# A change to a kernel

A Trainium2 kernel in raw Bass. Each change is traced through the code before it is run; then its result is given, and at the end why.

## The inputs

The reference program's inputs, by name, type and shape:

~~~text
L0_attn_input_states: float32 [2, 512, 512]
L0_attn_in_proj_w: float32 [18560, 512]
L0_attn_conv_w: float32 [10240, 1, 4]
L0_attn_conv_b: float32 [10240]
L0_attn_dt_bias: float32 [128]
L0_attn_A_log: float32 [128]
L0_attn_D: float32 [128]
L0_attn_norm_w: float32 [8192]
L0_attn_out_w: float32 [512, 8192]
L0_ffn_w1: float32 [1376, 512]
L0_ffn_w3: float32 [1376, 512]
L0_ffn_w2: float32 [512, 1376]
L0_ffn_lora_A1: float32 [16, 512]
L0_ffn_lora_B1: float32 [1376, 16]
L0_ffn_lora_A3: float32 [16, 512]
L0_ffn_lora_B3: float32 [1376, 16]
L0_ffn_lora_A2: float32 [16, 1376]
L0_ffn_lora_B2: float32 [512, 16]
~~~

## The kernel

This version passes the check below. Parts that the changes do not touch are left out, as marked.

~~~python
from contextlib import ExitStack
import concourse.bass as bass
from concourse import mybir
F32 = mybir.dt.float32
F32R = mybir.dt.float32r
ALU = mybir.AluOpType
ACT = mybir.ActivationFunctionType
P = 128
BATCH, SEQ, HID = 2, 512, 512
TOK = BATCH * SEQ
KT = HID // P
HEADS, HDIM, GROUPS = 128, 64, 8
GH = HEADS // GROUPS
GCH = GH * HDIM
CT = GCH // P
INTER = HEADS * HDIM
CHUNKS = TOK // P
SC = SEQ // P
# ... lines 19 to 30 left out
SQ = 32
QUADS = P // SQ
# ... lines 33 to 36 left out
TILE_ORDER = [t for s in SLOT_TILES for t in s]
TILES = len(TILE_ORDER)
# ... lines 39 to 52 left out
KINDS = 3
# ... lines 54 to 57 left out
STACK = 3 * 2 * RANK
# ... lines 59 to 79 left out
ACT_CDEC = (8, 15)
def some(n):
    return not isinstance(n, int) or n > 0
def up_part(i):
    return i // UP_TILES, i % UP_TILES // 2, i % 2
def rows_of(m):
    return P if m < FT - 1 else FLAST
def build(nc, x_in, wp_in, ow_in, wdt_in, par_in, dt_bias_in, a_log_in,
          w1_in, w3_in, w2_in, la_in, lb_in, l2_in, out):
    rows_dram = nc.dram_tensor("cum_scratch", (CHUNKS, HEADS, P), F32, kind="Internal").ap()
    ecum_dram = nc.dram_tensor("ecum_scratch", (CHUNKS, 2, HEADS // 2, P), F32, kind="Internal").ap()
    cols_dram = nc.dram_tensor("cols_scratch", (GROUPS, BATCH, P, UNIT_COLS), F32, kind="Internal").ap()
    xt_dram = nc.dram_tensor("xt_scratch", (2, P, GCH), F32, kind="Internal").ap()
    cdec_dram = nc.dram_tensor("cdec_scratch", (BATCH, GROUPS, GH * SC), F32, kind="Internal").ap()
    with ExitStack() as ctx:
        def sb(name, shape, dt=F32):
            return ctx.enter_context(nc.sbuf_tensor(name, shape, dt))
        def sem(name):
            return ctx.enter_context(nc.semaphore(name))
        x_h, x_l = sb("x_h", [P, KT, TOK], F32R), sb("x_l", [P, KT, TOK], F32R)
        acc = sb("acc", [P, CHUNKS, HID])
        ident, ones = sb("ident", [P, P]), sb("ones", [P, 1])
        ident_r = sb("ident_r", [P, P], F32R)
        minus_half, eps = sb("minus_half", [P, 1]), sb("eps", [P, 1])
        cdecT = sb("cdecT", [P, CHUNKS])
# ... lines 105 to 113 left out
        def under(name, shape):
            with nc.sbuf_tensor(name, shape, F32) as t:
                return t
        sgT = under("sgT", [P, BATCH, CT, SEQ])
        sgT_r = sc("sgT_r", [P, BATCH, CT, SEQ], F32R)
        x_ch = under("x_ch", [P, BATCH, CT, SEQ])
        x_chr = sc("x_chr", [P, BATCH, CT, SEQ], F32R)
        ow_h = sc("ow_h", [P, CT, HID], F32R)
        ow_raw = under("ow_raw", [P, CT, HID])
        ow_l = sc("ow_l", [P, CT, HID], F32R)
        w_h = sc("w_h", [P, WRING, PIECE], F32R)
        w_raw = under("w_raw", [P, WRING, PIECE])
        w_l = sc("w_l", [P, WRING, PIECE], F32R)
        bcT = under("bcT", [P, BATCH, 2, SEQ])
        bcTr = sc("bcTr", [P, BATCH, 2, SEQ], F32R)
        decay = sc("decay", [P, GH, P])
        ec_sq = under("ec_sq", [P, QUADS, CT, SQ])
        ec = sc("ec", [P, CT, P])
        xdt = sc("xdt", [P, GCH])
# ... lines 133 to 144 stand in the diff
        cdec = sc("cdec", [P, BATCH, GH, SC])
        par = sc("par", [P, BATCH, NPAR])
        scan_ctx.close()
        ffn_ctx = ctx
        def fb(name, shape, dt=F32):
            return ffn_ctx.enter_context(nc.sbuf_tensor(name, shape, dt))
        hidden_0a, hidden_1a = fb("hidden_0a", [P, CT, SEQ]), fb("hidden_1a", [P, CT, SEQ])
        hidden_0b = fb("hidden_0b", [P, FT - CT, SEQ])
        lbT = fb("lbT", [P, FFN], F32R)
# ... lines 154 to 162 left out
        w2_raw = under("w2_raw", [P, W2RING, 512])
# ... lines 164 to 198 left out
        colsT = [t[:, h * 512:(h + 1) * 512] for t in (xw, state) for h in range(2)]
# ... lines 200 to 206 left out
        MIDDLE = (GROUPS - 1) * CHUNKS + SC - 1
        def total_of(K):
            return xt[1][:, 0:1] if K == MIDDLE else cbb[:, 2 * P:2 * P + 1]
# ... lines 210 to 244 left out
        x_l_ready = sem("x_l_ready")
# ... lines 246 to 253 left out
        wl_ready = sem("wl_ready")
        owh_ready = sem("owh_ready")
        owl_ready = sem("owl_ready")
        pj_done = sem("pj_done")
        tap0_ready = sem("tap0_ready")
        tap_step = sem("tap_step")
        conv_ready = sem("conv_ready")
        silu_done = sem("silu_done")
        gate_done = sem("gate_done")
        early_gates = sem("early_gates")
        tx_done = sem("tx_done")
        x_turned = sem("x_turned")
        x_stored = [sem(f"x_stored{n}") for n in range(2)]
        x_fetched = sem("x_fetched")
        mt_done = sem("mt_done")
        in_done = sem("in_done")
        st_done = sem("st_done")
        out_done = sem("out_done")
        ss_done = sem("ss_done")
        decay_seen = sem("decay_seen")
        mask_ready = sem("mask_ready")
        exp_ready = sem("exp_ready")
        s_ready = sem("s_ready")
        xdt_ready = sem("xdt_ready")
        xw_ready = sem("xw_ready")
# ... lines 279 to 325 left out
        def tile_no(u, i):
            return u * TILES + i
# ... lines 328 to 342 left out
        def ahead(g, b, i, lead):
            gu, bu = following(g, b)
            if i + lead < TILES:
                return gu, bu, i + lead
            gu, bu = following(gu, bu)
            return gu, bu, i + lead - TILES
        def ahead_is(last, b, i, lead):
            return not last or (b == 0 and i + lead < TILES)
        def slot(last, k):
            b, c = k // SC, k % SC
            return [] if last and b == 1 else [FIRST_TILE[c] + n for n in range(len(SLOT_TILES[c]))]
        def up_no(i):
            return UP_FIRST + i
        def hidden_no(b, m):
            return b * FT + m
        def next_chunk(last, g, k):
            if k + 1 < CHUNKS:
# ... lines 360 to 376 stand in the diff
                sp.dma_start(w_raw[:, i % WRING, :], wp_in[gu, TILE_ORDER.index(tile_at(2 * gu + bu, i))]).then_inc(w_loaded[i % WRING], 16)
            def load_next_w(g, last, b, i):
                if ahead_is(last, b, i, WRING):
                    gu, bu = following(g, b)
                    sp.wait_ge(pj_done, tile_no(2 * gu + bu, i) + 1)
                    load_w(*ahead(g, b, i, WRING))
            def load_ow(g, js):
                if some(g):
                    sp.wait_ge(out_done, g * 2 * CHUNKS - 1 + js[0] // OW_EARLY)
# ... lines 386 to 393 left out
            def load_decay(g, k, q):
                src = rows_dram[k].rearrange("(n h) t -> n (h t)", h=QH)[g * QUARTERS + q]
                sp.dma_start(decay[:, quarter(q), :].rearrange("p h t -> p (h t)"),
                             src.unsqueeze(0).broadcast_to([P, QH * P])).then_inc(decay_loaded[q], 16)
            def load_ec(g, k):
                for a in range(2):
                    src = ecum_dram[k, a].rearrange("(g n) t -> g (n t)", g=GROUPS)[g]
                    sp.dma_start(ec[a * HDIM:(a + 1) * HDIM, :, :].rearrange("p n t -> p (n t)"),
                                 src.unsqueeze(0).broadcast_to([HDIM, CT * P])).then_inc(ec_loaded, 16)
            def store_x(g, k):
                K = g * CHUNKS + k
                sp.wait_ge(x_turned, turned_no(K))
                dst = xt_dram[K % 2].rearrange("(b t) (c f) -> c t b f", b=QUADS, c=QUADS)
                for q in range(QUADS):
                    sp.dma_start(dst[q], x_sq_of(k)[q * SQ:(q + 1) * SQ, :, :, :].rearrange("p b n t -> p b (n t)")
                                 ).then_inc(x_stored[K % 2], 16)
            def fetch_x(g, k):
                K = g * CHUNKS + k
# ... lines 412 to 419 stand in the diff
                             ncumT[:, seq(b)].rearrange("p (c t) -> p c t", c=SC)).then_inc(rows_stored, 16)
            def store_ecum(b):
                for a in range(2):
                    dst = ecum_dram.rearrange("c a m t -> a m c t")[a, :, b * SC:(b + 1) * SC, :]
                    src = ecumT[a:P:2, seq(b)].rearrange("p (c t) -> p c t", c=SC)
                    sp.dma_start(dst, src).then_inc(ecum_stored, 16)
            x_t = x_in.rearrange("(c p) n -> c p n", p=P)
            for c in range(CHUNKS):
                sp.dma_start(acc[:, c, :], x_t[c]).then_inc(x_loaded[c], 16)
# ... lines 429 to 439 left out
            def refill(i):
                sp.wait_ge(pj_done, i + 1)
                load_w(0, (i + WRING) // TILES, (i + WRING) % TILES)
            def store_cols(b, ks):
                for k in ks:
                    n = b * KINDS + k
                    sp.wait_ge(cols_out, n + 1)
                    dst = cols_dram.rearrange("g b p (k n) -> b k p g n", k=KINDS)[b, k]
                    sp.dma_start(dst, colsT[n % 4].rearrange("p (g n) -> p g n", g=GROUPS)).then_inc(cols_stored[n % 4], 16)
# ... lines 449 to 486 left out
            for i in range(15, TILES - 1):
# ... lines 488 to 509 left out
            def last_chunk(k):
                K = LAST * CHUNKS + k
                if k < CHUNKS - 1:
                    fetch_x(LAST, k + 1)
# ... lines 514 to 516 left out
                    if k == SC:
                        sp.wait_ge(x_stored[1], stored_no(K + 1))
                    sp.wait_ge(z_scaled, n_across(LAST, k + 1))
                    load_ec(LAST, k + 1)
                    if k == SC + 1:
                        store_x(LAST, k + 2)
# ... lines 523 to 535 left out
            def body(g, last):
                for k in range(CHUNKS):
# ... lines 538 to 544 left out
                    if c == 0:
                        gu, bu = following(g, b)
                        if some(K):
# ... lines 548 to 550 left out
                    if c < SC - 1:
                        fetch_x(gn, kn)
                    if k == 0:
                        if some(g):
                            load_next_w(g - 1, False, 1, TILES - 1)
                            load_ow(g, range(OW_EARLY, OW_EARLY + 2))
                        else:
                            refill(TILES - 1)
# ... lines 559 to 564 left out
                    if c == 0 and some(K):
                        sp.wait_ge(x_stored[1], stored_no(K + 1))
                    if more and kn % SC > 0:
                        if some(n_across(gn, kn)):
                            sp.wait_ge(z_scaled, n_across(gn, kn))
                        load_ec(gn, kn)
                    if c == 0 and k > 0:
                        load_next_w(g, last, b - 1, TILES - 1)
                    elif c > 0 and tiles:
                        load_next_w(g, last, b, tiles[0] - 1)
                    first = not some(K)
                    if not first:
                        load_next_w(g, last, b, tiles[0])
# ... lines 578 to 584 stand in the diff
                        load_next_w(g, last, b, i)
                    if c == SC - 1:
                        store_x(gn, kn + 1)
                    if k == CHUNKS - 1:
                        load_ow(g + 1, range(OW_EARLY))
                    if last and k == SC - 1:
                        first_up()
            body(0, False)
            for g in range(1, GROUPS - 1):
                body(g, False)
            body(GROUPS - 1, True)
            sp.wait_ge(out_done, 2 * KEND)
# ... lines 597 to 608 left out
        def _(pool):
# ... lines 610 to 633 left out
            def weigh_x(g, k):
                b, c = k // SC, k % SC
                if c == SC - 1:
                    return
                K = g * CHUNKS + k
                pool.wait_ge(xdt_ready, K + 1)
                if not (isinstance(g, int) and K == 0):
                    pool.wait_ge(st_done, n_state(g, k))
                else:
                    pool.wait_ge(cols_stored[0], 32)
# ... lines 644 to 663 stand in the diff
            def square_sum(g, k):
                K = g * CHUNKS + k
                pool.wait_ge(sq_ready, K + 1)
                pool.tensor_tensor(y[:, 0:4, :], y[:, 0:4, :], y[:, 4:8, :], ALU.add).then_inc(sum_step, 1)
                pool.wait_ge(sum_step, 2 * K + 1)
                pool.tensor_tensor(y[:, 0:2, :], y[:, 0:2, :], y[:, 2:4, :], ALU.add).then_inc(sum_step, 1)
                pool.wait_ge(sum_step, 2 * K + 2)
                pool.tensor_tensor(y[:, 0, :], y[:, 0, :], y[:, 1, :], ALU.add).then_inc(sum_ready, 1)
            def inverse_root(g, k):
# ... lines 673 to 680 left out
            for n in range(LEAD + TILES):
                if n == LEAD + TILES - 1:
                    weigh_x(0, 0)
                w_low(0, n // TILES, n % TILES)
# ... lines 685 to 737 left out
            def body(g, last):
                for k in range(CHUNKS):
# ... lines 740 to 766 left out
                    if some(g * CHUNKS + k):
# ... lines 768 to 801 left out
        def _(act):
# ... lines 803 to 806 left out
            def w_high(gu, bu, i):
                s, u = i % WRING, 2 * gu + bu
                act.wait_ge(w_loaded[s], (u * (TILES // WRING) + i // WRING + 1) * 16)
# ... lines 810 to 853 left out
                act.wait_ge(mask_ready, (g * CHUNKS + k) * QUARTERS + q + 1)
                for h in range(q * QH, (q + 1) * QH):
                    last = act.activation(decay[:, h, :], decay[:, h, :], ACT.Exp, bias=cols[:, b, CUM, c, h:h + 1], scale=-1.0)
                last.then_inc(exp_ready, 1)
            def copy_b(g, k):
                K = g * CHUNKS + k
                act.wait_ge(mt_done, K + 1)
                act.activation(b_tok_h[:, :], cbb[:, P:2 * P], ACT.Copy).then_inc(b_tok_ready, 1)
            def xw_high(g, k):
                if k % SC == SC - 1:
                    return
                act.wait_ge(xw_ready, n_state(g, k) + 1)
                act.activation(xw_h[:, :], xw[:, :], ACT.Copy).then_inc(xw_h_ready, 1)
            def gT_high(g, k):
                K, b, c = g * CHUNKS + k, k // SC, k % SC
                act.wait_ge(g_ready, K + 1)
                if some(K):
                    act.wait_ge(out_done, 2 * K)
                act.activation(gT_h[:, :, :], sgT[:, b, :, tok(c)], ACT.Copy).then_inc(gTh_ready, 1)
            def square(g, k):
                K, b, c = g * CHUNKS + k, k // SC, k % SC
                act.wait_ge(g_ready, K + 1)
                if some(K):
                    act.wait_ge(ss_done, K)
                act.activation(y[:, :, :], sgT[:, b, :, tok(c)], ACT.Square, scale=GCH ** -0.5).then_inc(sq_ready, 1)
# ... lines 879 to 913 left out
            for i in range(TILES - 1):
# ... lines 915 to 920 left out
                if i < TILES - 2:
                    w_high(0, (i + LEAD) // TILES, (i + LEAD) % TILES)
# ... lines 923 to 953 left out
            drain(0, 0, TILES - 1)
# ... lines 955 to 990 left out
            def last_chunk(k):
                pairs = LAST_PAIRS[k]
                if k == SC:
# ... lines 994 to 999 left out
                    gate(LAST, 1, TILES - 1)
# ... lines 1001 to 1047 left out
            def body(g, last):
                for k in range(CHUNKS):
# ... lines 1050 to 1092 left out
                    first = not some(g * CHUNKS + k)
                    if first:
# ... lines 1095 to 1100 left out
                    if first:
                        tile(tiles[2:3])
                    copy_b(gn, kn)
                    if k == 0:
                        if not first:
                            ow_high(g, OW_EARLY)
                        ow_high(g, OW_EARLY + 1)
                    if not first:
                        tile(tiles[1:2])
                    exps(gn, kn, 0)
                    if k == 0:
                        if not first:
# ... lines 1113 to 1121 left out
                    if not first:
                        tile(tiles[3:-1])
                    exps(gn, kn, 3)
                    if first:
# ... lines 1126 to 1137 left out
            act.wait_ge(out_done, 2 * KEND)
# ... lines 1139 to 1156 left out
        def _(dve):
# ... lines 1158 to 1176 left out
            def norm_low(k, c):
                dve.wait_ge(x_h_ready, k * CHUNKS + c + 1)
                dve.tensor_tensor(x_l[:, :, tok(c)], norm_bank(k, c)[:, :].rearrange("p (k t) -> p k t", k=KT),
                                  x_h[:, :, tok(c)].bitcast(F32), ALU.subtract).then_inc(x_l_ready, 1)
# ... lines 1181 to 1251 left out
                    dve.scalar_tensor_tensor(out=conv(bu, t)[:, s:], in0=bank_of(u, i)[:, 0:SEQ - s], scalar=w,
                                             in1=conv(bu, t)[:, s:], op0=ALU.mult, op1=ALU.add
                                             ).then_inc(conv_ready if s == TAPS - 1 else tap_step, 1)
            def ow_low(g, j):
                dve.wait_ge(owh_ready, g * CT + j + 1)
                dve.scalar_tensor_tensor(out=ow_l[:, j, :], in0=ow_raw[:, j, :], scalar=par[:, 0, NORM0 + j:NORM0 + j + 1],
                                         in1=ow_h[:, j, :].bitcast(F32), op0=ALU.mult, op1=ALU.subtract).then_inc(owl_ready, 1)
            def scale_x(g, k):
                K, b, c = g * CHUNKS + k, k // SC, k % SC
# ... lines 1261 to 1267 stand in the diff
                    dve.wait_ge(in_done, K * QUARTERS)
                    if (k - 1) % SC < SC - 1:
                        dve.wait_ge(xw_ready, n_state(*((g, k) if k else (g - 1, CHUNKS))))
                if on_pe(K):
                    for h in range(2):
                        last = dve.tensor_tensor(per_head(xdt[:, half(h)]), per_head(xt[h][:, :]),
# ... lines 1274 to 1280 stand in the diff
                    by = dts[:, a, :].unsqueeze(2).unsqueeze(3).broadcast_to([P, CT, QUADS // 2, SQ])
                    last = dve.tensor_tensor(xd[:, a, :, :, :], xs[:, a, :, :, :], by, ALU.mult)
                last.then_inc(xdt_ready, 1)
# ... lines 1284 to 1289 stand in the diff
                    dve.wait_ge(st_done, n_state(g, k - 2))
                if c == SC - 1:
                    dve.wait_ge(st_done, n_state(g, k - 1))
                dve.transpose(x_sq_of(k).rearrange("p b n t -> p n b t"), x_ch[:, b, :, tok(c)]).then_inc(x_turned, 1)
            def scores(g, k, q):
                K = g * CHUNKS + k
                if q == 0:
                    dve.wait_ge(b_tok_ready, K + 1)
                    dve.tensor_tensor(b_tok_l[:, :], cbb[:, P:2 * P], b_tok_h[:, :].bitcast(F32), ALU.subtract).then_inc(b_low_ready, 1)
                dve.wait_ge(exp_ready, K * QUARTERS + q + 1)
                d = decay[:, quarter(q), :]
                dve.tensor_tensor(d, d, cbb[:, 0:P].unsqueeze(1).broadcast_to([P, QH, P]), ALU.mult).then_inc(s_ready, 1)
# ... lines 1302 to 1320 left out
            def gated(g, k):
                K, b, c = g * CHUNKS + k, k // SC, k % SC
                if c == 0:
                    dve.wait_ge(gate_done, gate_no(2 * g + b, CT))
                    if K == 0:
                        dve.wait_ge(early_gates, EARLY_GATES // 2)
                dve.wait_ge(y_ready, K + 1)
                for h in range(2):
                    s = sgT[:, b, h * 4:h * 4 + 4, tok(c)]
                    dve.tensor_tensor(s, yb[h][:, :].rearrange("p (n t) -> p n t", n=4), s, ALU.mult
                                      ).then_inc(g_ready if h else g_half, 1)
# ... lines 1332 to 1339 left out
            def add_state(g, k):
                c = k % SC
                if c == SC - 1:
                    return
                dve.wait_ge(st_done, n_state(g, k) + 1)
                if c > 0:
                    dve.wait_ge(state_faded, n_fade(g, k) + 1)
                if isinstance(g, int) and g == 0 and k == 0:
                    dve.wait_ge(cols_stored[2], 16)
                    dve.wait_ge(cols_stored[3], 16)
                for h in range(2):
                    if c > 0:
                        last = dve.tensor_tensor(state[:, half(h)], state[:, half(h)], xt[h][:, :], ALU.add)
                    else:
                        last = dve.tensor_copy(state[:, half(h)], xt[h][:, :])
                last.then_inc(state_ready, 1)
            def mean_square(g, k):
                K = g * CHUNKS + k
                dve.wait_ge(ss_done, K + 1)
                dve.tensor_scalar(mean_sq[:, :], total_of(K), EPS, None, ALU.add).then_inc(mean_ready, 1)
            def accumulate(g, k):
                K = g * CHUNKS + k
                dve.wait_ge(out_done, 2 * K + 2)
                dve.wait_ge(rstd_ready, K + 1)
                dve.scalar_tensor_tensor(out=acc[:, k, :], in0=ob[:, :], scalar=rstd[:, 0:1], in1=acc[:, k, :],
                                         op0=ALU.mult, op1=ALU.add).then_inc(acc_ready, 1)
            def copy_cols(b):
                for k in range(KINDS):
# ... lines 1368 to 1372 left out
                    dst = colsT[m % 4].rearrange("p (g c h) -> p g c h", g=GROUPS, c=SC)
                    dve.tensor_copy(dst, src).then_inc(cols_out, 1)
            for i in range(TILES):
# ... lines 1376 to 1390 left out
            for q in range(QUARTERS):
                scores(0, 0, q)
# ... lines 1393 to 1420 left out
                dve.tensor_tensor(w2_full[m], w2_full[m], (cbb, ob)[m % 2][0:r, :], ALU.add).then_inc(merged, 1)
            def hid_low(m):
                r = rows_of(m)
                dve.wait_ge(hid_h_ready, m + 1)
                for b in range(BATCH):
                    last = dve.tensor_tensor(hid_l[0:r, m % FHID, seq(b)], hidden[b][m][0:r, :],
                                             hid_h[0:r, m % FHID, seq(b)].bitcast(F32), ALU.subtract)
                last.then_inc(hid_l_ready, 1)
            def last_chunk(k):
# ... lines 1430 to 1438 stand in the diff
                    lb_low()
                    low_low(0)
                    for q in range(QUARTERS):
                        scores(LAST, k + 1, q)
                    gate_up(pairs[0])
                    return
                gate_up(pairs[0] - 1)
                fade(LAST, k)
                add_skip(LAST, k)
                add_state(LAST, k)
                mean_square(LAST, k - 1)
                gated(LAST, k)
                if k == SC + 1:
                    turn_x(LAST, k + 2)
                if k < CHUNKS - 1:
                    scale_x(LAST, k + 1)
                accumulate(LAST, k - 1)
# ... lines 1456 to 1460 left out
                if k < CHUNKS - 1:
                    for q in range(QUARTERS):
                        scores(LAST, k + 1, q)
                    gate_up(pairs[1])
                    norm_low(1, k - 1)
                else:
# ... lines 1467 to 1469 left out
                    mean_square(LAST, k)
                    accumulate(LAST, k)
# ... lines 1472 to 1475 left out
            def body(g, last):
                for k in range(CHUNKS):
# ... lines 1478 to 1486 left out
                        last_chunk(k)
                        continue
                    late = last and c == SC - 1
                    before = (g, k - 1) if k else (g - 1, CHUNKS - 1)
                    first = not some(g * CHUNKS + k)
                    if late:
                        norm_apply(1, 0)
                        norm_apply(1, 1)
# ... lines 1495 to 1504 stand in the diff
                        gated(g, k)
                    if c == 1:
                        turn_x(g, k + 2)
                    if c == SC - 1:
                        turn_x(gn, kn + 2)
                    if late:
                        norm_low(1, 0)
                        norm_low(1, 1)
                        accumulate(*before)
                        turn_x(gn, kn + 1)
# ... lines 1515 to 1517 left out
                        for q in range(QUARTERS):
                            scores(gn, kn, q)
                        mean_square(g, k)
                        norm_low(1, 2)
                        accumulate(g, k)
                        norm_moments(1, c)
                        continue
                    taps_of(tiles[:1])
# ... lines 1526 to 1536 stand in the diff
                        if first:
                            fade(gn, kn)
                    if last and c == SC - 2:
                        norm_moments(1, 0)
                        norm_moments(1, 1)
                    taps_of(tiles[1:2])
                    if k == 0 and not first:
# ... lines 1544 to 1550 stand in the diff
                    if k == 0:
                        scale_across(gn, kn)
                        for j in range(OW_EARLY + 2, CT):
                            ow_low(g, j)
                        scores(gn, kn, 0)
                        scores(gn, kn, 1)
                    scores(gn, kn, 2)
                    if k == 0:
                        scores(gn, kn, 3)
                    taps_of(tiles[3:-1])
                    if k > 0:
                        scores(gn, kn, 3)
# ... lines 1563 to 1579 left out
        def _(pe):
            def split_product(dst, terms, more=False, opens=True):
                for k, (wh, wl, xh, xl) in enumerate(terms):
                    pe.matmul(dst, wh, xh, start=(opens and k == 0), stop=False)
                    pe.matmul(dst, wh, xl, start=False, stop=False)
                    last = pe.matmul(dst, wl, xh, start=False, stop=(k == len(terms) - 1 and not more))
                return last
            def norm_transpose(k, c):
                pe.wait_ge(xn_ready, k * CHUNKS + c + 1)
# ... lines 1589 to 1595 stand in the diff
                    pe.wait_ge(gate_done, gate_no(2 * GROUPS - 1, CT) - 1)
                if k == 1 and c > SC:
                    pe.wait_ge(x_l_ready, CHUNKS + c)
                for q in range(KT):
                    last = pe.transpose(norm_bank(k, c)[:, tok(q)].bitcast(F32R), normed(k, c, y_r, sgT_r)[:, q, :], ident_r[:, :])
                last.then_inc(xnT_psum, 1)
            def project(gu, bu, i):
                u = 2 * gu + bu
                first = isinstance(u, int) and u == 0
                s = i % WRING
                pe.wait_ge(wl_ready, tile_no(u, i) + 1)
                if first and FIRST_WIDE <= i < FIRST_WIDE + 2:
                    pe.wait_ge(x_l_ready, i + 3)
                else:
                    back = 4 if first and i >= 2 * FIRST_WIDE or isinstance(u, int) and u == 1 and i < 2 else 2
                    if first and FIRST_WIDE + 2 <= i < 2 * FIRST_WIDE:
                        back = 4
                    tu, ti = (u, i - back) if i >= back else (u - 1, TILES + i - back)
                    if some(ti + 1) and (not first or i >= back):
                        kind, t = tile_at(tu, ti)
                        if kind == "c":
                            pe.wait_ge(conv_ready, conv_no(tu, t) + 1)
                        else:
                            pe.wait_ge(gate_done, gate_no(tu, t) + 1)
                split_product(bank_of(u, i)[:, :], [(w_h[:, s, tok(q)], w_l[:, s, tok(q)], x_h[:, q, seq(bu)], x_l[:, q, seq(bu)])
                                                for q in range(KT)]).then_inc(pj_done, 1)
            def turn_x(g, k):
# ... lines 1623 to 1630 stand in the diff
                for n in range(CT):
                    last = pe.transpose(xt_r[n // 4][:, tok(n % 4)], x_chr[:, b, n, tok(c)], ident_r[:, :])
                last.then_inc(tx_done, 1)
            def match(g, k):
                K, b, c = g * CHUNKS + k, k // SC, k % SC
                if some(K):
                    pe.wait_ge(s_ready, K * QUARTERS)
                if some(K - 1):
                    pe.wait_ge(mean_ready, K - 1)
                pe.transpose(cbb[:, P:2 * P].bitcast(F32R), bcTr[:, b, 0, tok(c)], ident_r[:, :])
                pe.matmul(cbb[:, 0:P], bcT[:, b, 0, tok(c)], bcT[:, b, 1, tok(c)], start=True, stop=True).then_inc(mt_done, 1)
            def inside(g, k):
                K, c = g * CHUNKS + k, k % SC
                pe.wait_ge(xdt_ready, K + 1)
                if c > 0:
                    pe.wait_ge(z_scaled, n_across(g, k) + 1)
                elif some(K):
# ... lines 1648 to 1672 left out
            def new_state(g, k):
# ... lines 1674 to 1678 left out
                if some(n_state(g, k)):
                    pe.wait_ge(state_ready, n_state(g, k))
                if on_pe(K):
                    pe.wait_ge(xdt_ready, K + 1)
                if g == GROUPS - 1 and k in (SC, CHUNKS - 2):
                    pe.wait_ge(x_l_ready, CHUNKS + k - 1)
                if K == MIDDLE + 1:
# ... lines 1686 to 1689 left out
            def out_half(g, k, part):
# ... lines 1691 to 1701 left out
                if part == 0:
                    pe.wait_ge(gTh_ready, K + 1)
                    if some(K):
# ... lines 1705 to 1709 left out
                if k == 0:
                    low_rows()
                    pe.wait_ge(owl_ready, g * CT + OW_EARLY * (part + 1))
                    last = low_weights()
                else:
                    low_weights()
                    last = low_rows()
                last.then_inc(out_done, 1)
            def square_total(g, k):
# ... lines 1719 to 1725 stand in the diff
            def step_product(b):
                dst = dt_bank[b][:, :]
                pe.wait_ge(x_h_ready, SC * (b + 1))
                for q in range(KT):
                    pe.matmul(dst, wdt_h[:, tok(q)], x_h[:, q, seq(b)], start=(q == 0), stop=False)
                pe.wait_ge(wdt_l_ready, 1)
                for q in range(KT):
                    pe.matmul(dst, wdt_l[:, tok(q)], x_h[:, q, seq(b)], start=False, stop=False)
                pe.wait_ge(x_l_ready, SC * (b + 1))
                for q in range(KT):
                    last = pe.matmul(dst, wdt_h[:, tok(q)], x_l[:, q, seq(b)], start=False, stop=(q == KT - 1))
# ... lines 1737 to 1755 left out
            for i in range(TILES):
                project(0, 0, i)
# ... lines 1758 to 1766 left out
            project(0, 1, 0)
            pe.wait_ge(cols_out, KINDS * BATCH)
            turn_x(0, 0)
            LAST = GROUPS - 1
            KEND = GROUPS * CHUNKS
            def low_product(b):
                dst, rank = low_bank[b][0:STACK, :], [slice(q * STACK, (q + 1) * STACK) for q in range(KT)]
                pe.wait_ge(x_h_ready, CHUNKS + SC * (b + 1))
                for q in range(KT):
                    pe.matmul(dst, la_h[:, rank[q]], x_h[:, q, seq(b)], start=(q == 0), stop=False)
                    pe.matmul(dst, la_l[:, rank[q]], x_h[:, q, seq(b)], start=False, stop=False)
                pe.wait_ge(x_l_ready, CHUNKS + SC * (b + 1))
                for q in range(KT):
                    last = pe.matmul(dst, la_h[:, rank[q]], x_l[:, q, seq(b)], start=False, stop=(q == KT - 1))
# ... lines 1781 to 1798 left out
                b, m, w = up_part(i)
                pe.wait_ge(low_l_ready, 2 * b + 2)
                pe.matmul(pj[w][0:rows_of(m), :], lb[m], low[b][w], start=False, stop=True).then_inc(pj_done, 1)
            def second_lora(m):
                if m >= 2:
                    pe.wait_ge(merged, m - 1)
                pe.matmul((cbb, ob)[m % 2][0:rows_of(m), :], a2[m], b2, start=True, stop=True).then_inc(lora_psum, 1)
            def last_chunk(k):
                t = 2 * LAST_PAIRS[k][0]
                inside(LAST, k)
                if k > SC:
                    square_total(LAST, k - 1)
                new_state(LAST, k)
                if k == SC:
                    project(LAST, 1, TILES - 1)
                    match(LAST, k + 1)
                    norm_transpose(1, k - 1)
                    across(LAST, k + 1)
                    pe.wait_ge(la_l_ready, 1)
                    pe.wait_ge(gate_done, gate_no(2 * GROUPS - 1, CT))
                    low_product(0)
                    out_half(LAST, k, 0)
                    up(t, False)
                    pe.wait_ge(lb_l_ready, 1)
                    up_lora(t)
                    up(t + 1)
                    out_half(LAST, k, 1)
                    up(t + 2)
                    up(t + 3)
                elif k < CHUNKS - 1:
# ... lines 1829 to 1851 left out
            def body(g, last):
                for k in range(CHUNKS):
# ... lines 1854 to 1857 left out
                    def projects(ii):
                        for i in ii:
                            project(gu, bu, i)
                    if last and b == 1:
                        last_chunk(k)
                        continue
                    first = not some(g * CHUNKS + k)
                    if first:
                        projects(tiles[1:2])
                    inside(g, k)
                    if first:
# ... lines 1869 to 1878 stand in the diff
                        projects(tiles[:1])
# ... lines 1880 to 1886 stand in the diff
                        match(gn, kn)
                    if c == SC - 1:
                        if not last:
                            projects(tiles[1:])
                        out_half(g, k, 0)
                        if last:
                            norm_transpose(1, 2)
                            square_total(g, k)
                        out_half(g, k, 1)
# ... lines 1896 to 1902 stand in the diff
                    if k == 0:
                        projects(tiles[-1:])
                        out_half(g, k, 1)
                    else:
                        out_half(g, k, 1)
                        projects(tiles[-1:])
            body(0, False)
            for g in range(1, GROUPS - 1):
                body(g, False)
# ... lines 1912 to 1948 left out
def kernel(**inputs):
# ... lines 1950 to 1964 left out
    wp = np.stack([(wx if kind == "c" else wg)[:, t] for kind, t in TILE_ORDER], axis=1)
# ... lines 1966 to 2005 left out
    args = [nc.dram_tensor(k, v.shape, mybir.dt.from_np(v.dtype), kind="ExternalInput").ap() for k, v in arrays.items()]
    args.append(nc.dram_tensor("out", (TOK, HID), F32, kind="ExternalOutput").ap())
# ... lines 2008 to 2010 left out
~~~

## The check

Each version is built for the chip and then run in the instruction-level simulator with its race detector on. The run must end, and the outputs must be finite and agree with the reference within bounds. A version can fail by a data race, a semaphore race, a deadlock, NaN or inf, wrong values, a read of memory that it has not written, or a refusal by the build. The simulator fills memory that was never written with NaN and refuses most reads of bytes that still belong to an earlier tile. The race detector takes semaphore waits and drains, with what follows from them, as order. Queue order serves between TensorE's matmuls and transposes, except in the row-tile case below; on another engine it does not order a compute instruction's write after an earlier compute instruction's read, whatever the distance. It also counts as data races, when nothing orders them, two engines on one PSUM bank and 32-partition quadrant, reads included; two matmuls from different row tiles of one tiling mode into one bank and quadrant; and two Pool instructions in which different Q7 cores both read or both write the same 16 partitions, the cores being counted from each operand's start partition. A wait on an engine's compute instruction covers its earlier compute instructions. Most reads of SBUF or PSUM bytes last written under another tensor's name are refused, padding included.

## Change 1, to the kernel above

~~~diff
--- before.py
+++ after.py
@@ -133,12 +133,14 @@
         xw_h = sc("xw_h", [P, GCH], F32R)
         xw = under("xw", [P, GCH])
         xw_sq = under("xw_sq", [P, QUADS, CT, SQ])
+        xl_sq = under("xl_sq", [P, QUADS, CT, SQ])
         xw_l = sc("xw_l", [P, GCH], F32R)
         state = sc("state", [P, GCH])
         y = under("y", [P, CT, P])
         y_r = sc("y_r", [P, CT, P], F32R)
         gT_h = sc("gT_h", [P, CT, P], F32R)
         x_rows = under("x_rows", [P, GCH])
+        gT_sq = under("gT_sq", [P, QUADS, CT, SQ])
         gT_l = sc("gT_l", [P, CT, P], F32R)
         b_tok_h, b_tok_l = sc("b_tok_h", [P, P], F32R), sc("b_tok_l", [P, P], F32R)
         cols = sc("cols", [P, BATCH, KINDS, SC, GH])
@@ -360,17 +362,17 @@
                 return True, g, k + 1
             return not last, g + 1, 0
         def x_sq_of(k):
-            return ec_sq if k % SC == 1 else xw_sq
+            return (gT_sq, ec_sq, xl_sq, xw_sq)[k % SC]
+        def rows_at(k):
+            return xw if k % SC == 0 else x_rows
         def on_pe(K):
-            return K % SC == 0 or K < SC - 1
-        def pe_no(K):
-            return K + 1 if K < SC - 1 else SC - 1 + K // SC
+            return K < SC - 1
         def moved_no(K):
-            return 1 if K < SC else (SC - 1) * (K // SC - 1) + K % SC + 1
+            return K - SC + 2
         def turned_no(K):
             return moved_no(K) + (0, 1, -1, 0)[K % SC]
         def stored_no(K):
-            return 16 * QUADS * (K // 2 if K % 2 else K // SC)
+            return 16 * QUADS * (K // 2 if K % 2 else K // 2 - 1)
         @block.sync
         def _(sp):
             def load_w(gu, bu, i):
@@ -412,8 +414,9 @@
                 if on_pe(K):
                     return
                 sp.wait_ge(x_stored[K % 2], stored_no(K))
-                sp.wait_ge(out_done, 2 * (K - 1))
-                sp.dma_start(x_rows[:, :], xt_dram[K % 2]).then_inc(x_fetched, 16)
+                if k % SC > 0:
+                    sp.wait_ge(out_done, 2 * (K - 1))
+                sp.dma_start(rows_at(k)[:, :], xt_dram[K % 2]).then_inc(x_fetched, 16)
             def store_rows(b):
                 cs = slice(b * SC, (b + 1) * SC)
                 sp.dma_start(rows_dram[cs].rearrange("c h t -> h c t"),
@@ -578,7 +581,9 @@
                     if c == 1:
                         store_x(g, k + 2)
                     if c == SC - 1:
+                        store_x(gn, kn)
                         store_x(gn, kn + 2)
+                        fetch_x(gn, kn)
                     if k == 0 and not first:
                         load_ow(g, range(OW_EARLY + 2, CT))
                     for i in tiles[2 if first else 1:-1]:
@@ -644,20 +649,22 @@
                     pool.wait_ge(cols_stored[1], 32)
                 if c == 2:
                     pool.wait_ge(x_stored[1], stored_no(K + 1))
-                elif c == 0 and some(K):
-                    pool.wait_ge(x_stored[0], stored_no(K + 2))
                 pool.tensor_tensor(per_head(xw[:, :]), per_head(xdt[:, :]), spread(cols[:, b, ELAST, c, :], HDIM),
                                    ALU.mult).then_inc(xw_ready, 1)
             def xw_low(g, k):
-                b, c = k // SC, k % SC
+                K, b, c = g * CHUNKS + k, k // SC, k % SC
                 if c == SC - 1:
                     return
                 pool.wait_ge(xw_h_ready, n_state(g, k) + 1)
+                if c == 0 and some(K):
+                    pool.wait_ge(x_stored[0], stored_no(K + 2))
                 pool.tensor_tensor(xw_l[:, :], xw[:, :], xw_h[:, :].bitcast(F32), ALU.subtract).then_inc(xw_l_ready, 1)
             def gT_low(g, k):
                 K, b, c = g * CHUNKS + k, k // SC, k % SC
                 pool.wait_ge(gTh_ready, K + 1)
-                if not on_pe(K + 1):
+                if c == SC - 1 and K < GROUPS * CHUNKS - 1:
+                    pool.wait_ge(x_stored[0], stored_no(K + 1))
+                elif K < GROUPS * CHUNKS - 1 and not on_pe(K + 1):
                     pool.wait_ge(xdt_ready, K + 2)
                 pool.tensor_tensor(gT_l[:, :, :], sgT[:, b, :, tok(c)], gT_h[:, :, :].bitcast(F32),
                                    ALU.subtract).then_inc(gTl_ready, 1)
@@ -1261,7 +1268,7 @@
                 if c == 0:
                     dve.wait_ge(unit_loaded[b], g * 32 + 32)
                 if on_pe(K):
-                    dve.wait_ge(tx_done, pe_no(K))
+                    dve.wait_ge(tx_done, K + 1)
                 else:
                     dve.wait_ge(x_fetched, 16 * moved_no(K))
                 if not (isinstance(g, int) and K == 0):
@@ -1274,7 +1281,7 @@
                                                  spread(cols[:, b, DT, c, h * 8:h * 8 + 8], HDIM), ALU.mult)
                     last.then_inc(xdt_ready, 1)
                     return
-                xs = x_rows.rearrange("p (a s n t) -> p a n s t", a=2, s=QUADS // 2, n=CT)
+                xs = rows_at(k).rearrange("p (a s n t) -> p a n s t", a=2, s=QUADS // 2, n=CT)
                 xd = xdt.rearrange("p (n a s t) -> p a n s t", n=CT, a=2, s=QUADS // 2)
                 dts = cols[:, b, DT, c, :].rearrange("p (n a) -> p a n", a=2)
                 for a in range(2):
@@ -1284,6 +1291,8 @@
             def turn_x(g, k):
                 K, b, c = g * CHUNKS + k, k // SC, k % SC
                 dve.wait_ge(silu_done, conv_no(2 * g + b, CONV_TILES))
+                if c == 0:
+                    dve.wait_ge(out_done, 2 * (K - 1))
                 if c == 1:
                     dve.wait_ge(z_scaled, n_across(g, k))
                 if c == 2:
@@ -1430,9 +1439,9 @@
                 pairs = LAST_PAIRS[k]
                 if k == SC:
                     add_skip(LAST, k)
-                    add_state(LAST, k)
                     norm_apply(1, k - 1)
                     gated(LAST, k)
+                    add_state(LAST, k)
                     norm_low(1, k - 1)
                     scale_x(LAST, k + 1)
                     scale_across(LAST, k + 1)
@@ -1495,10 +1504,16 @@
                     if k != 1:
                         fade(g, k)
                     add_skip(g, k)
+                    if c == SC - 1:
+                        turn_x(gn, kn)
                     if first:
                         gated(g, k)
                         add_state(g, k)
                         taps_of(tiles[2:3])
+                    elif c == 0:
+                        mean_square(*before)
+                        gated(g, k)
+                        add_state(g, k)
                     else:
                         add_state(g, k)
                         mean_square(*before)
@@ -1526,11 +1541,13 @@
                     if k == 0 and not first:
                         for j in range(OW_EARLY // 2):
                             ow_low(g, j)
+                    if c == SC - 1:
+                        accumulate(*before)
+                        turn_x(gn, kn + 1)
+                        scores(gn, kn, 0)
                     scale_x(gn, kn)
-                    if not first:
+                    if not first and c < SC - 1:
                         accumulate(*before)
-                    if c == SC - 1:
-                        turn_x(gn, kn + 1)
                     if k == 0:
                         for j in range(OW_EARLY + 1 if first else OW_EARLY // 2, OW_EARLY + 2):
                             ow_low(g, j)
@@ -1544,7 +1561,8 @@
                         fade(gn, kn)
                     if k > 0:
                         scale_across(gn, kn)
-                        scores(gn, kn, 0)
+                        if c < SC - 1:
+                            scores(gn, kn, 0)
                         scores(gn, kn, 1)
                     if not first:
                         taps_of(tiles[2:3])
@@ -1589,7 +1607,7 @@
                 if k == 0 and c >= 4:
                     pe.wait_ge(x_l_ready, c - 3)
                 if k == 1 and c == 2:
-                    pe.wait_ge(xdt_ready, (GROUPS - 1) * CHUNKS + SC + 1)
+                    pe.wait_ge(x_l_ready, CHUNKS + 1)
                 if k == 1 and c in (SC, SC + 1):
                     pe.wait_ge(state_ready, n_state(GROUPS - 1, c + 2))
                 if k == 1 and c == SC - 1:
@@ -1623,8 +1641,6 @@
                 K, b, c = g * CHUNKS + k, k // SC, k % SC
                 if c == 0:
                     pe.wait_ge(silu_done, conv_no(2 * g + b, CONV_TILES))
-                if K == MIDDLE + 1:
-                    pe.wait_ge(x_l_ready, CHUNKS + 2)
                 if some(K):
                     pe.wait_ge(xdt_ready, K)
                     pe.wait_ge(state_ready, n_state(g, k))
@@ -1719,7 +1735,7 @@
                 K = g * CHUNKS + k
                 pe.wait_ge(sum_ready, K + 1)
                 if K == MIDDLE:
-                    pe.wait_ge(xdt_ready, K + 2)
+                    pe.wait_ge(x_l_ready, CHUNKS + 2)
                 pe.matmul(total_of(K), y[:, 0, :], ones[:, :], start=True, stop=True).then_inc(ss_done, 1)
             pe.wait_ge(const_ready, 1)
             pe.wait_ge(turn_ready, 1)
@@ -1869,10 +1885,15 @@
                         projects(tiles[2:3])
                     if not first:
                         square_total(*((g, k - 1) if k else (g - 1, CHUNKS - 1)))
+                    late_state = c == 0 and not first
+                    if late_state:
+                        projects(tiles[:1])
                     new_state(g, k)
                     if first:
                         projects(tiles[3:4])
-                    if not first:
+                    if late_state:
+                        projects(tiles[1:2])
+                    elif not first:
                         if last and c == SC - 1:
                             norm_transpose(1, 0)
                             norm_transpose(1, 1)
@@ -1880,7 +1901,6 @@
                     if last and c == SC - 1:
                         match(gn, kn)
                         projects(tiles[1:-1])
-                        turn_x(gn, kn)
                     else:
                         if on_pe(gn * CHUNKS + kn):
                             turn_x(gn, kn)
@@ -1896,7 +1916,7 @@
                         continue
                     across(gn, kn)
                     if not first:
-                        projects(tiles[1:3])
+                        projects(tiles[2 if c == 0 else 1:3])
                     out_half(g, k, 0)
                     if not first:
                         projects(tiles[3:-1])
~~~

### Trace

1. Hunks in order:
- SBUF names: `xl_sq` lies under `xw_l`, `gT_sq` under `gT_l`.
- Helpers: `x_sq_of`, new `rows_at`, `on_pe`, `moved_no`, `stored_no`; `pe_no` goes.
- `fetch_x`: target `rows_at(k)`; the `out_done` wait only for k % SC > 0.
- SP body, c == 3: `store_x(gn, kn)` added before `store_x(gn, kn + 2)`, `fetch_x(gn, kn)` after it.
- Pool: the `x_stored[0]` wait moves from `weigh_x` to `xw_low`; `gT_low` waits on `x_stored[0]` at c == 3.
- DVE `scale_x`: `tx_done` count K + 1, source `rows_at(k)`.
- DVE `turn_x`: c == 0 waits on `out_done`.
- DVE `last_chunk` and `body`: `gated` before `add_state` at c == 0, `turn_x(gn, kn)` at c == 3, `accumulate`, `scores` and `turn_x(gn, kn + 1)` moved.
- PE: waits in `norm_transpose`, `turn_x`, `square_total`; projections around `new_state` at c == 0; a `turn_x` call removed.

2. Counts. Now `on_pe(K)` holds for K = 0, 1, 2, so chunks 3, 4, 5, ... go through DRAM. `moved_no(K) = K - SC + 2` gives 1, 2, 3, 4, 5 for K = 3 to 7. DVE turns in this order: K = 3 at k = 1; then at k = 3 K = 4, K = 6, K = 5; then K = 7 at k = 5; then 8, 10, 9 at k = 7. `turned_no` gives 3→1, 4→2, 6→3, 5→4, 7→5, 8→6, 10→7, 9→8. Every number matches the order. `fetch_x` runs in K order, so 16 * `moved_no` also matches, and `tx_done` counts 1, 2, 3 for K = 0, 1, 2.

3. Values of `stored_no`. Each store issues four DMAs of 16, 64 in all. Even K: 4→64, 6→128, 8→192, 10→256. Odd K: 3→64, 5→128, 7→192. As totals these agree with the order of the stores on each semaphore. Whether 64 can be reached by other increments is taken up in step 6.

4. Staging buffers. K = 4 turns into `gT_sq`, under `gT_l`. `turn_x` with c == 0 waits `out_done` >= 2 * (K - 1) = 6, which covers both halves of chunk 2, the last reader of the old `gT_l`. The next writer of `gT_l` is `gT_low(3)`, which waits `x_stored[0]` >= 64, the store of K = 4. K = 6 turns into `xl_sq` under `xw_l`, after `st_done` >= `n_state(g, 4)` = 3, the last product using `xw_l`. `xw_low(4)` then waits for `x_stored[0]` >= 128. The SBUF intent is consistent, given complete stores.

5. The DRAM side. `xt_dram` has shape (2, P, GCH), and a store writes `xt_dram[K % 2]`. At g = 0, k = 3, `next_chunk` gives kn = 4, and SP runs:
`store_x(gn, kn)`: wait `x_turned` >= 2, four DMAs to `xt_dram[0]`.
`store_x(gn, kn + 2)`: K = 6, wait `x_turned` >= 3, four DMAs, also to `xt_dram[0]`.
`fetch_x(gn, kn)`: wait `x_stored[0]` >= 64, read `xt_dram[0]` into `xw`.
Both stores cover the whole of `xt_dram[0]` with the same `dst` view. Does anything order the first store's completion before the second store? `store_x` holds only the wait on `x_turned`. The third increment comes from DVE's `turn_x(K = 6)`, whose waits are `silu_done` and `st_done` >= 3. Could DVE have learned of the store of K = 4 before that? The other waiter for 64 is Pool's `gT_low(3)`. Its result reaches DVE by `gTl_ready`, then PE's `out_half(3)`, then `out_done` >= 8, which `accumulate(0, 3)` takes at k = 4. That lies after `turn_x(K = 6)`. The `accumulate(*before)` calls at k = 3 concern chunk 2, and `gated(3)` takes `y_ready` >= 4, whose producer precedes `out_half(3)`. No printed path closes the gap. The two stores sit on one issuing queue, but the Trainium skill's DMA page says that two DMAs through the same engine are not ordered and that only the completion semaphore orders them. The write-after-write pair is unordered.

6. The fetch of K = 4. It is issued after the store of K = 6 and waits only for 64. Its read of `xt_dram[0]` is therefore unordered with the write of K = 6. The 64 can also be made of increments from both groups of DMAs; the DMA page warns of exactly this for two DMAs in flight on one semaphore. Could the fetch still get chunk 4's rows? Only if the store of K = 6 lands late. If it lands first, `scale_x(0, 4)` forms `xdt` from chunk 6's x. So a semaphore race and wrong values stand behind the data race.

7. Was the odd parity built the same way? K = 3 is stored at k = 1 and fetched at k = 2; K = 5 is stored only at the end of k = 3. By then `fetch_x(3)` has completed and `scale_x(3)` has waited for it, before DVE's later turns signal SP. K = 7 is stored at k = 5, after K = 5's fetch and `scale_x(5)` at k = 4; DVE's `turn_x` of K = 7 follows that wait. Here the parity alternates safely. Only the even half receives two stores back to back. At k = 7 the same happens with K = 8 and K = 10.

8. Deadlock. `scale_x(0, 4)` waits for `x_fetched` >= 32; SP reaches that fetch only after `x_turned` >= 3. DVE does `turn_x(4)` and `turn_x(6)` before `scale_x`, so the wait is met. `turn_x(4)` needs `out_done` 6; PE issues `out_half(2)` during its k = 2, and `gT_low(2)` needs `xdt_ready` >= 4 from `scale_x(3)`, also in DVE's k = 2. No cycle appears before the stores in step 5.

9. `rows_at(4)` is `xw`. The old `xw` contents were read by `xw_high(2)` and `xw_low(2)`, upstream of `new_state(2)`; `st_done` >= 3 was taken by DVE before it signalled the turn of K = 6, so those readers are behind the fetch. The store of K = 3 from `xw_sq` was completed by `fetch_x(3)`'s wait. This place closes.

10. The PE hunks: `late_state` projects `tiles[:1]`, then `tiles[1:2]`, then from 2; no tile is lost or repeated in those lines. They run at c == 0 with K > 0, so after k = 3.

11. Weighing: the earliest fault is in group 0 at k = 3. The DMAs that write `xt_dram[0]` for K = 4 and K = 6 have no order on any schedule, and the second is issued before the fetch whose wait could expose the mixed semaphore count. The read of `xt_dram[0]` by the fetch races as well. The semaphore race and wrong values rank after it. The forecast is a data race in DRAM.

Verdict before the run: it fails with a data race (chance of passing: 4 in 100).

### Result

The version failed with a data race.

~~~text
RaceCondition: Single-core race (core 0)
WRITE(xt_scratch) without proper synchronization with prior op WRITE(xt_scratch) that updates x_stored0 to 16, but this WRITE only waited on x_stored0 >= 0. Both are SDMA packets (numbered per (queue, engine) ring, over the whole run, in the order their producers registered them): prior is packets on HWDGE queue of SP (qSPDynamicHW) engines 0,1,2,3,4,5,6,7,8,9,10,11,12,13,14,15 (#110 on engine 0); current is packets on HWDGE queue of SP (qSPDynamicHW) engines 0,1,2,3,4,5,6,7,8,9,10,11,12,13,14,15 (#114 on engine 0): same ring (engine 0), but no packet from #110 up to (not including) #114 carri [cut]
Prior Instruction I-243 :  SP DMACopy wait:S[x_turned]>=2 out=[dt.float32@xt_scratch_set:[[1024, 32], [32768, 4], [1, 256]]] in=[dt.float32@gT_sq_set:[[1024, 32], [256, 4], [1, 256]]] queue=qSPDynamicHW mode=Copy oob_is_err=True cce_op=AluOpType.bypass single_packet=False ant_dge_precooked=True  update:S[x_stored0]+=16
Current Instruction I-248 :  SP DMACopy wait:S[x_turned]>=3 out=[dt.float32@xt_scratch_set:[[1024, 32], [32768, 4], [1, 256]]] in=[dt.float32@xl_sq_set:[[1024, 32], [256, 4], [1, 256]]] queue=qSPDynamicHW mode=Copy oob_is_err=True cce_op=AluOpType.bypass single_packet=False ant_dge_precooked=True  update:S[x_stored0]+=16
~~~

## Trying a fix

Steps 5 and 6 found it: I-243 is the K = 4 store (`x_turned` >= 2), I-248 the K = 6 store (`x_turned` >= 3), both into `xt_dram[0]`. The cut message starts with this pair. K = 4 must be stored and fetched completely before K = 6 overwrites it.

~~~diff
--- before.py
+++ after.py
@@ -583,6 +583,7 @@
                     if c == SC - 1:
                         store_x(gn, kn)
+                        fetch_x(gn, kn)
+                        sp.wait_ge(x_fetched, 16 * moved_no(gn * CHUNKS + kn))
                         store_x(gn, kn + 2)
-                        fetch_x(gn, kn)
                     if k == 0 and not first:
                         load_ow(g, range(OW_EARLY + 2, CT))
~~~

The fetch takes 64 before K = 6 can add to that semaphore, and the new wait for 32 orders its DRAM read before the next write. The earlier fetch still has `xw` free: `x_turned` >= 2 carries `out_done` >= 6, behind `new_state(2)` and its low and high parts. DVE turns K = 6 before `scale_x(0, 4)`, so no cycle shows. The moved waits near the last group's left-out lines remain the main risk. Chance of passing: 66 in 100.

The patched version failed with a data race.

~~~text
RaceCondition: Single-core race (core 0)
WRITE(xw) without proper synchronization with prior op WRITE(xl_sq) which is DVE instruction #226, but this WRITE is only synchronized with DVE instructions through #222. The current op is SDMA packets on HWDGE queue of SP (qSPDynamicHW) engines 0,1,2,3,4,5,6,7,8,9,10,11,12,13,14,15 (#114 on engine 0).
Prior Instruction I-8659 : DVE StreamTranspose wait:S[st_done]>=3 out=[dt.float32@xl_sq_set:[[1024, 128], [32, 8], [256, 4], [1, 32]]] in=[dt.float32@x_ch_set+4352:[[8192, 128], [512, 8], [1, 128]]]  update:S[x_turned]++1
Current Instruction I-248 :  SP DMACopy wait:S[x_stored0]>=64 out=[dt.float32@xw_set:[[1024, 128], [1, 1024]]] in=[dt.float32@xt_scratch_set:[[1024, 128], [1, 1024]]] queue=qSPDynamicHW mode=Copy oob_is_err=True cce_op=AluOpType.bypass single_packet=False ant_dge_precooked=True  update:S[x_fetched]+=16
~~~

### A second try, on top of the first

The first DRAM pair is gone, but the patch fell short: it moved the fetch ahead of work that it must follow. I-8659 turns K = 6 into `xl_sq`; I-248, now the fetch of K = 4, writes `xw` and is ordered only through DVE #222, not #226. `under` frees its range at once, so `xw`, `xw_sq`, `xl_sq` and then `xw_l` begin at one address; step 4 omits this. The K = 6 store must finish reading those bytes before the fetch, so K = 4 and K = 6 must both rest in DRAM. `xt_dram` needs a slot per residue modulo 4, and fetch and `gT_low(3)` must wait for 128, since 64 can mix both stores. SP keeps its `x_fetched` wait: `gT_low(3)` no longer carries `xdt_ready` to the next fetch.

~~~diff
--- before.py
+++ after.py
@@ -90,5 +90,5 @@
     ecum_dram = nc.dram_tensor("ecum_scratch", (CHUNKS, 2, HEADS // 2, P), F32, kind="Internal").ap()
     cols_dram = nc.dram_tensor("cols_scratch", (GROUPS, BATCH, P, UNIT_COLS), F32, kind="Internal").ap()
-    xt_dram = nc.dram_tensor("xt_scratch", (2, P, GCH), F32, kind="Internal").ap()
+    xt_dram = nc.dram_tensor("xt_scratch", (SC, P, GCH), F32, kind="Internal").ap()
     cdec_dram = nc.dram_tensor("cdec_scratch", (BATCH, GROUPS, GH * SC), F32, kind="Internal").ap()
     with ExitStack() as ctx:
@@ -406,5 +406,5 @@
                 K = g * CHUNKS + k
                 sp.wait_ge(x_turned, turned_no(K))
-                dst = xt_dram[K % 2].rearrange("(b t) (c f) -> c t b f", b=QUADS, c=QUADS)
+                dst = xt_dram[K % SC].rearrange("(b t) (c f) -> c t b f", b=QUADS, c=QUADS)
                 for q in range(QUADS):
                     sp.dma_start(dst[q], x_sq_of(k)[q * SQ:(q + 1) * SQ, :, :, :].rearrange("p b n t -> p b (n t)")
@@ -414,8 +414,8 @@
                 if on_pe(K):
                     return
-                sp.wait_ge(x_stored[K % 2], stored_no(K))
+                sp.wait_ge(x_stored[K % 2], stored_no(K if k % SC else K + 2))
                 if k % SC > 0:
                     sp.wait_ge(out_done, 2 * (K - 1))
-                sp.dma_start(rows_at(k)[:, :], xt_dram[K % 2]).then_inc(x_fetched, 16)
+                sp.dma_start(rows_at(k)[:, :], xt_dram[K % SC]).then_inc(x_fetched, 16)
             def store_rows(b):
                 cs = slice(b * SC, (b + 1) * SC)
@@ -583,7 +583,7 @@
                     if c == SC - 1:
                         store_x(gn, kn)
+                        store_x(gn, kn + 2)
                         fetch_x(gn, kn)
                         sp.wait_ge(x_fetched, 16 * moved_no(gn * CHUNKS + kn))
-                        store_x(gn, kn + 2)
                     if k == 0 and not first:
                         load_ow(g, range(OW_EARLY + 2, CT))
@@ -665,5 +665,5 @@
                 pool.wait_ge(gTh_ready, K + 1)
                 if c == SC - 1 and K < GROUPS * CHUNKS - 1:
-                    pool.wait_ge(x_stored[0], stored_no(K + 1))
+                    pool.wait_ge(x_stored[0], stored_no(K + 3))
                 elif K < GROUPS * CHUNKS - 1 and not on_pe(K + 1):
                     pool.wait_ge(xdt_ready, K + 2)
~~~

K = 4 and K = 6 now use different DRAM slots, and the fetch into `xw` waits for 128, the complete reads of `gT_sq` and `xl_sq`. No printed wait remains on a partial even total. Waiting on `x_fetched` keeps the next fetch's increments behind DVE's count and depends only on the DMA. `turn_x(6)` precedes everything that needs `gT_low(3)`, so no cycle shows. The last group's left-out lines could still hide a race or deadlock. Chance of passing: 72 in 100.

The patched version passed the check.

The run confirms that the two patches together pass the check (the patched version was not run on a chip). They cure both faults and keep the route of change 1. `gT_low(3)` gives up an overlap: needing only the `gT_sq` store, it waits for both, as they share `x_stored[0]`. "`gT_low(3)` no longer carries `xdt_ready`" is false: with `on_pe(4)` true it carried none before. That `xt_dram` needs a slot per residue is too strict: K = 4 and K = 6 need separate slabs, while by step 7 the odd chunks could share one, which was not run. The counts of 128 and SP's `x_fetched` wait were not tested alone.

## Why change 1 failed

The deciding rule is on the Trainium skill's DMA page: a DMA's write is not ordered after an earlier DMA's write, even on one engine and queue, and the completion semaphore is what orders them. Before the change `K % SC == 0` stayed on PE, so slab 0 took only K = 6, 10 and so on; `fetch_x` and `scale_x` of 6 came before the turn of 10. A chip would be harmed too: the fetch of K = 4 can read chunk 6's rows.

The second run showed a fault in SBUF. Tensors declared with `under` in a row occupy the same bytes, so a fetch into `xw` must follow both the transpose into `xl_sq` and the store's read of it. Before the change every `fetch_x` wrote `x_rows`, away from those bytes.

The trace in hindsight. Step 9 is false where it says that the place closes, and so is step 4 where it calls the SBUF intent consistent: neither sees that `xw` and `xl_sq` share bytes. In change 1 the fetch of K = 4 writes `xw` after a wait for 64 only, while the store of K = 6 may still read `xl_sq`; the wait for 128 in `xw_low(4)` comes after that fetch and after `weigh_x(4)`. The first run stopped before this pair. The second showed the transpose into `xl_sq` against the fetch, a pair that the first patch made: in change 1 SP waits for `x_turned` >= 3 before that fetch. The store's read against the fetch was not shown by a run. Step 5 decided the verdict with the two stores into `xt_dram[0]`, and the first result settles them.

The recount of steps 2 and 3 holds: turn numbers 2 and 3, store counts 64 and 128. The unordered DRAM read and the mixed count of step 6 were not run on their own; the patched version has neither, with a slab for each residue and waits for 128. The DVE order at k = 3 and the PE order in step 8 rest partly on left-out lines. Step 8 checks deadlock only up to the first stores, and the trace does not follow the last group; the patched version ran through both.

To carry over. When a change sends more chunks through a DRAM ring indexed by parity, list the stores per slab in issue order and find, for each, the completion wait, direct or through other engines, on the previous store and fetch of that slab. One DMA queue does not supply it: within a ring a later write follows an earlier read but not an earlier write, and across the engines nothing is ordered. Then do the same for the SBUF bytes that the staging and target tensors share.
